# A change to a kernel

A Trainium2 kernel in raw Bass. Each change is traced through the code before it is run; then its result is given, and at the end why.

## The inputs

The reference program's inputs, by name, type and shape:

~~~text
L0_attn_x: float32 [4, 1024, 128]
L0_attn_W_Q: float32 [512, 128]
L0_attn_W_K: float32 [512, 128]
L0_attn_W_V: float32 [512, 128]
L0_attn_W_g_w: float32 [512, 128]
L0_attn_W_g_b: float32 [512]
L0_attn_W_O: float32 [128, 512]
L0_attn_decay_log: float32 [8]
L0_ffn_router_w: float32 [8, 128]
L0_ffn_w1: float32 [8, 256, 128]
L0_ffn_w2: float32 [8, 128, 256]
L1_attn_norm_w: float32 [128]
L1_attn_Win: float32 [128, 256]
L1_attn_b_in: float32 [256]
L1_attn_conv_w: float32 [256, 1, 4]
L1_attn_conv_b: float32 [256]
L1_attn_A: float32 [256, 16, 16]
L1_attn_Bm: float32 [256, 16, 1]
L1_attn_Cm: float32 [256, 1, 16]
L1_attn_Wout: float32 [256, 128]
L1_attn_b_out: float32 [128]
L1_ffn_router_w: float32 [128, 8]
L1_ffn_w1: float32 [8, 128, 512]
L1_ffn_b1: float32 [8, 512]
L1_ffn_w2: float32 [8, 512, 128]
L1_ffn_b2: float32 [8, 128]
L1_ffn_sw1: float32 [128, 512]
L1_ffn_sb1: float32 [512]
L1_ffn_sw2: float32 [512, 128]
L1_ffn_sb2: float32 [128]
~~~

## The kernel

This version passes the check below. Parts that the changes do not touch are left out, as marked.

~~~python
from contextlib import ExitStack
import numpy as np
import concourse.bass as bass
from concourse import mybir
F32 = mybir.dt.float32
U32 = mybir.dt.uint32
ALU = mybir.AluOpType
ACT = mybir.ActivationFunctionType
AX = mybir.AxisListType
P = 128
BATCH, SEQ, D = 4, 1024, 128
CHUNKS = SEQ // P
WIDE = BATCH * P
HEADS, DK = 8, 64
# ... lines 15 to 19 left out
def at(i, per_turn, k):
    return i * per_turn + k
def wide(ap, n=BATCH):
    return ap.rearrange("p (b f) -> p b f", b=n)
class Scope:
    def __init__(self, nc, ctx, name):
        self.nc, self.ctx, self.name = nc, ctx, name
    def sb(self, name, cols, parts=P):
        return self.ctx.enter_context(self.nc.sbuf_tensor(f"{self.name}_{name}", [parts, cols], F32))
    def bank(self, name):
        return self.ctx.enter_context(self.nc.psum_tensor(f"{self.name}_{name}", [P, 512], F32))
    def sem(self, name):
        return self.ctx.enter_context(self.nc.semaphore(f"{self.name}_{name}"))
TILES = BATCH * CHUNKS
EXPERTS = 8
HID0, HID1 = 256, 512
CAPACITY = int(np.ceil(2 * 1.25 * BATCH * SEQ / EXPERTS))
BIG = 3.0e38
GROUP = 2 * P
ROW = D + 1
# ... lines 40 to 50 stand in the diff
        self.mean, self.var, self.vpe, self.rstd, self.mhalf, self.apart, self.wide_var, self.both = (
            S.sb(n, TILES) for n in "mean var vpe rstd mhalf apart wide_var both".split())
    def of_chunk(self, dve, xs, i):
        for b in range(BATCH):
            last = dve.bn_stats(self.stats[:, bass.ds(i * 6 * BATCH + 6 * b, 6)], xs[:, bass.ds(i * WIDE + b * P, P)])
        return last
class Front:
    def __init__(self, S, ident, of, turns=2):
        self.ident, self.of = ident, of
        self.xn = [S.sb(f"xn{k}", WIDE) for k in range(turns)]
        self.turn = [S.bank(f"turn{k}") for k in range(turns)]
        self.filled, self.moments, self.rstd_ready, self.held = (
            S.sem(n) for n in "filled moments rstd_ready held".split())
# ... lines 64 to 68 left out
        for tiles in parts:
# ... lines 70 to 76 left out
        mean, var, vpe, apart = (t[:, tiles] for t in (self.of.mean, self.of.var, self.of.vpe, self.of.apart))
# ... lines 78 to 95 left out
    def transpose(self, pe, i, k):
        pe.wait_ge(self.normal, i + 1)
        for b in range(BATCH):
            mm = pe.transpose(self.turn[k][:, b * P:(b + 1) * P], self.xn[k][:, b * P:(b + 1) * P], self.ident[:, :])
# ... lines 100 to 107 stand in the diff
                                           for n in ("first_row", "weights_at"))
def attention_phase(nc, xs, of, x, wq, wk, wv, wg, bg, wo, decay_all, decay_pair, ident_d, lag_d, causal_d, tpos_d, left_d,
                    queue, results, coming, sorting, table, sorted_rows, router, rank, before,
# ... lines 111 to 119 stand in the diff
        best, next_best, top = (S.sb(n, BATCH) for n in "best next_best top".split())
        count, blocks, until = (S.sb(n, EXPERTS) for n in "count blocks until".split())
# ... lines 122 to 126 left out
        ident, lag, causal, tpos = S.sb("ident", P), S.sb("lag", P), S.sb("causal", P), S.sb("tpos", P)
# ... lines 128 to 149 left out
        front = Front(S, ident, of, 1)
        turn, stp = front.turn[0], S.bank("stp")
# ... lines 152 to 157 left out
        CLEAR, NOTHING = queue_view.shape[1] // CHUNKS, results_view.shape[1] // CHUNKS
        empty = S.sb("empty", CLEAR)
        zero = S.sb("zero", NOTHING)
        v4 = v1[:, :].rearrange("p (b h j) -> p b h j", b=BATCH, h=HEADS)
# ... lines 162 to 168 stand in the diff
        all_regions = sorted_rows[0:EXPERTS * REGION, :].rearrange("(e c p r) f -> c p e (r f)", e=EXPERTS, c=CHUNKS, p=P)
        NTABLES, NWEIGHTS = 8, 5
        LAST = CHUNKS - 1
        def of_pair(t, p):
# ... lines 173 to 179 stand in the diff
                if c == 1:
                    sp.wait_ge(s["loaded"], 16 * NWEIGHTS)
                sp.dma_start(xs[:, c * WIDE:(c + 1) * WIDE].rearrange("p (b f) -> p b f", b=BATCH),
# ... lines 183 to 194 stand in the diff
                for c in range(CHUNKS):
                    sp.dma_start(view[:, c * width:(c + 1) * width], blank[:, :]).then_inc(s["region_cleared"], 16)
            sp.wait_ge(s["region_cleared"], 16 * (3 * CHUNKS + 1))
            sp.wait_ge(s["coming_in"], 16 * len(coming))
        @block.scalar
        def _(act):
# ... lines 201 to 235 left out
            def rows_of(j):
# ... lines 237 to 249 stand in the diff
                    rows_of(i - 1)
                if not (last and p >= PAIRS - AHEAD_PAIRS):
                    evacuated(*target(i, p))
                if p == 1 and not last:
# ... lines 254 to 259 stand in the diff
                act.activation(mask[:, h * P:(h + 1) * P], lag[:, :], ACT.Exp,
# ... lines 261 to 264 left out
            act.activation(kpow[:, :], lg[:, 0:HEADS], ACT.Exp, scale=left[:, 0:1]).then_inc(s["tables"], 1)
            act.activation(gchunk[:, :], lg[:, HEADS:], ACT.Exp, scale=float(P)).then_inc(s["tables"], 1)
            act.wait_ge(s["gmul"], 2)
# ... lines 268 to 277 stand in the diff
            with act.Fori(0, LAST - 3) as k:
# ... lines 279 to 281 left out
            for p in range(1, PAIRS):
# ... lines 283 to 292 stand in the diff
            pool.memset(zero[:, :], 0.0).then_inc(s["zeroed"], 1)
# ... lines 294 to 309 stand in the diff
            def deviations(j):
                pool.wait_ge(s["sort"], at(j, SORT_STEPS, DEVIATING))
                pool.sem_inc(front.held, 1)
# ... lines 313 to 327 stand in the diff
                pool.sem_inc(front.held, 1)
# ... lines 329 to 335 stand in the diff
                pool.sem_inc(s["sent"], 1)
# ... lines 337 to 341 left out
            def step(i, p, last=False, sorts=True, sends=True, lands=True):
                if p == 1 and sorts:
                    deviations(i - 1)
                if not (last and p >= PAIRS - AHEAD_PAIRS):
                    decayed_queries(*target(i, p))
                if p == 1 and sends:
                    rows_kept(i - 2)
                if p == 2 and sends:
                    sent_off(i - 2, range(0, 3))
                if p == 3 and sends:
                    sent_off(i - 2, range(3, 6))
                if p == 0 and lands:
                    sent_off(i - 3, range(6, 8))
                    landed(i - 3)
# ... lines 356 to 362 left out
            step(1, 0, lands=False)
# ... lines 364 to 377 stand in the diff
                step(k + 3, 0)
            for p in range(1, PAIRS):
                step(LAST - 1, p)
            for p in range(PAIRS):
# ... lines 382 to 392 stand in the diff
            def token_columns(i):
# ... lines 394 to 436 left out
            def carried(i, p, first):
# ... lines 438 to 441 left out
                for b in range(BATCH):
                    cols = slice(p * WIDE + b * P, p * WIDE + (b + 1) * P)
                    for h in range(2):
                        rows = slice(h * DK, (h + 1) * DK)
# ... lines 446 to 457 stand in the diff
                mm.then_inc(s["sort_mm"], 1)
            def counted(j, bank=stp, within=WITHIN, totals=TOTALS):
                pe.wait_ge(s["sort"], at(j, SORT_STEPS, CHOSEN))
                pe.matmul(bank[:, within], before[:, :], either[:, :], start=True, stop=True)
# ... lines 462 to 468 stand in the diff
                    pe.wait_ge(s["yT"], at(i, 4, p))
# ... lines 470 to 495 left out
            def step(i, p, first=False, last=False, sorts=True, places=True):
                ahead_of = (i, p - 1) if p else (i - 1, PAIRS - 1)
                scores(i, p, first)
                carried(i, p, first)
                if not first and not (last and p):
                    new_state(*ahead_of, sorts, places)
                if not last:
                    keys_turned(i, p, first, sorts)
                ahead = not (last and p >= PAIRS - AHEAD_PAIRS)
                if ahead:
                    queries_keys(*target(i, p))
                if p == 1 and places:
                    if last:
                        pe.wait_ge(s["res"], at(i, 1, 1))
                    else:
                        pe.wait_ge(s["state"], at(i, 4, 5))
                    counted(i - 2)
                if p == 3 and sorts:
                    if last:
                        pe.wait_ge(s["put"], at(i - 2, PLACED, SUMS_READ))
                    else:
                        pe.wait_ge(s["state"], at(i, 4, 7))
                    logits_of(i - 1)
                if not first:
# ... lines 520 to 526 stand in the diff
                values(i, p)
                if ahead:
                    values_gates(*target(i, p))
                if p == 1 and not last:
                    pe.wait_ge(s["yT"], at(i, 4, 2))
                    token_columns(i + 1)
                if p == 2 and sorts:
                    pe.wait_ge(s["yT"], at(i, 4, 3))
                    rows_turned(i - 1)
                if p == 0 and not first:
                    pe.wait_ge(s["state"], at(i, 4, 4))
                    combined(i - 1)
# ... lines 539 to 546 left out
            step(0, 0, first=True, sorts=False, places=False)
# ... lines 548 to 554 stand in the diff
            step(2, 0, places=False)
# ... lines 556 to 576 left out
        def _(dve):
# ... lines 578 to 586 left out
            dve.tensor_tensor(tmp[:, :], tmp[:, :], dl[:, :], ALU.min).then_inc(s["decays"], 1)
# ... lines 588 to 591 left out
            dve.scalar_tensor_tensor(lg[:, :], dl[:, :], 0.0, tmp[:, :], ALU.min, ALU.subtract).then_inc(s["decays"], 1)
# ... lines 593 to 645 left out
                dve.tensor_tensor(apart, mean_even, mean_odd, ALU.subtract).then_inc(s["sort"], 1)
                dve.tensor_tensor(mean, mean_even, mean_odd, ALU.add).then_inc(s["sort"], 1)
                dve.tensor_tensor(var, var_even, var_odd, ALU.add).then_inc(s["sort"], 1)
                after(j, 4)
                dve.scalar_tensor_tensor(apart, apart, 0.25, apart, ALU.mult, ALU.mult).then_inc(s["sort"], 1)
                dve.tensor_scalar(mean, mean, 0.5, None, ALU.mult).then_inc(s["sort"], 1)
                after(j, 6)
                dve.scalar_tensor_tensor(var, var, 1.0 / D, apart, ALU.mult, ALU.add).then_inc(s["sort"], 1)
                after(j, 7)
                dve.tensor_scalar(vpe, var, LN_EPS, None, ALU.add).then_inc(s["sort"], 1)
# ... lines 656 to 659 left out
                dve.tensor_copy(gain[:, :], of.rstd[:, tiles]).then_inc(s["sort"], 1)
# ... lines 661 to 665 left out
                dve.tensor_reduce(best[:, :], by_token(values), AX.X, ALU.max).then_inc(s["sort"], 1)
                after(j, n + 1)
                dve.tensor_tensor(by_expert(eq), by_expert(values), spread(best), ALU.is_equal).then_inc(s["sort"], 1)
                after(j, n + 2)
                dve.tensor_tensor(by_expert(eq), by_expert(eq), RK, ALU.mult).then_inc(s["sort"], 1)
                after(j, n + 3)
                dve.tensor_reduce(top[:, :], by_token(eq), AX.X, ALU.max).then_inc(s["sort"], 1)
                after(j, n + 4)
                dve.tensor_tensor(by_expert(mask), by_expert(eq), spread(top), ALU.is_equal).then_inc(s["sort"], 1)
# ... lines 675 to 678 left out
                dve.tensor_copy(by_expert(logits), bank[:, cols].rearrange("p (b e) -> p e b", b=BATCH)).then_inc(s["sort"], 1)
            def chosen(j):
                after(j, LOGITS_READ)
                largest(j, LOGITS_READ, logits, best, first_mask)
                dve.scalar_tensor_tensor(rest[:, :], first_mask[:, :], -BIG, logits[:, :], ALU.mult, ALU.add
                                         ).then_inc(s["sort"], 1)
# ... lines 685 to 718 stand in the diff
                if not first and not (last and p):
                    kept_state(*ahead_of)
                masked(i, p)
                if p == 1 and not last:
                    dve.wait_ge(front.rstd_ready, 3 if sorts else 2)
# ... lines 724 to 735 stand in the diff
                if p == 1 and sorts:
                    shifts(i - 1)
                if p == 3 and sorts and not last:
                    chosen(i - 1)
# ... lines 740 to 748 left out
            for p in range(1, PAIRS):
                step(0, p, sorts=False, places=False)
                for c in (2 * p, 2 * p + 1):
# ... lines 752 to 758 stand in the diff
                step(1, p, places=False)
# ... lines 760 to 768 left out
            gated(LAST, PAIRS - 1)
# ... lines 770 to 779 stand in the diff
            def tabled(ins):
                done[0] += 1
                ins.then_inc(s["put"], 1)
                dve.wait_ge(s["put"], at(CHUNKS, PLACED, done[0]))
# ... lines 784 to 804 left out
            tabled(dve.tensor_scalar(offset[o, :], offset[o, :], float(EXPERTS * REGION), None, ALU.min))
# ... lines 806 to 815 stand in the diff
    chain(dve.tensor_reduce(best, by_expert(values), AX.X, ALU.max))
# ... lines 817 to 820 left out
def mixture_phase(nc, name, act_fn, W1, W2, ident, table, sorted_rows, results):
    with ExitStack() as ctx:
# ... lines 823 to 841 stand in the diff
        def _(sp):
            with sp.Fori(0, TABLE // BODY) as k:
# ... lines 844 to 850 stand in the diff
        @block.gpsimd
        def _(pool):
            pool.sem_inc(s["sent"], BODY)
            def sent_back(k, q):
                pool.wait_ge(s["outs"], at(k, BODY, q + 3))
                pool.sem_inc(s["held"], 1)
# ... lines 857 to 875 left out
        def _(pe):
            pe.sem_inc(s["hid"], 2)
            pe.sem_inc(s["outp"], 2)
            def turned(k, q):
# ... lines 880 to 886 stand in the diff
                pe.wait_ge(s["cols"], at(k, BODY, q + 3))
# ... lines 888 to 925 left out
        def _(dve):
            dve.sem_inc(s["cols"], 2)
            dve.sem_inc(s["outs"], 2)
            dve.sem_inc(s["rows_read"], BODY)
            def second_weights(k, q):
                e = dve.value_load(table.weights_at[0:1, bass.ds(k * BODY + q, 1)], min_val=0, max_val=(EXPERTS - 1) * HID0)
                dve.wait_ge(s["outp"], at(k, BODY, q + 1))
                dve.tensor_copy(w2[q % 2][:, :], W2[:, bass.ds(e, HID0)]).then_inc(s["w2_in"], 1)
            def columns_of(k, q, ahead=False):
                dve.wait_ge(s["turned"], at(k, BODY, q + 1))
                dve.wait_ge(s["hid"], at(k, BODY, q + 1))
# ... lines 937 to 949 stand in the diff
# ... lines 950 to 961 left out
IN_FLIGHT, KEPT_BACK = 3, 16
class Routing:
    def __init__(self, S, t):
        self.ident, self.before, self.R = S.sb("ident", P), S.sb("before", P), S.sb("router", EXPERTS)
        self.rank, self.place = S.sb("rank", EXPERTS), S.sb("place", EXPERTS)
        self.left, self.tpos = S.sb("left", 1), S.sb("tpos", CAPACITY // P)
        self.loads = [(self.ident, t["ident"]), (self.before, t["before"]), (self.R, t["router1"]),
                      (self.left, t["left"]), (self.tpos, t["tpos"][:, 0:CAPACITY // P])]
def routed_phase(nc, xs, of, queue_in, results, out, routing, w1, w2, b1, b2, sw1, sw2, sb1, sb2):
    with ExitStack() as ctx:
        S = Scope(nc, ctx, "routed")
        HB = HID1 // P
        NE = EXPERTS * TILES
        ident, before, R, left, tpos = routing.ident, routing.before, routing.R, routing.left, routing.tpos
        restart = S.sb("restart", 2 * NE)
        lane, steps = S.sb("lane", 1), S.sb("steps", CAPACITY // P)
        position = S.sb("position", CAPACITY // P)
        second_choice = S.sb("second_choice", SLOTS // P)
        taken = S.sb("taken", EXPERTS)
# ... lines 981 to 983 left out
        XN, XT = S.sb("XN", TILES * ROW), S.sb("XT", CHUNKS * WIDE)
# ... lines 985 to 988 left out
        best, second, w_a, w_b = (S.sb(n, TILES) for n in ("best", "second", "w_a", "w_b"))
        slot_f = S.sb("slot_f", 2 * TILES)
        slot = ctx.enter_context(nc.sbuf_tensor("routed_slot", [P, 2 * TILES], U32))
        target = ctx.enter_context(nc.sbuf_tensor("routed_target", [P, 2 * KEPT_BACK], U32))
# ... lines 993 to 996 left out
        hT = [S.sb(f"hT{k}", HB * WIDE) for k in range(2)]
        xc = [S.sb(f"xc{k}", WIDE) for k in range(2)]
        rows = [S.sb(f"rows{k}", 2 * ROW) for k in range(4)]
        cols = [S.sb(f"cols{k}", GROUP) for k in range(2)]
        outs = [S.sb(f"outs{k}", GROUP) for k in range(KEPT_BACK)]
        back = [XN, XT]
        front = Front(S, ident, of)
        banks = [S.bank(f"hid{k}") for k in range(4)]
        outp = [S.bank(f"outp{k}") for k in range(2)]
# ... lines 1006 to 1010 left out
        written = [S.sem(f"written{k}") for k in range(IN_FLIGHT)]
        shared_loads = [(SW1, sw1), (SW2, sw2), (SB1, sb1), (SB2, sb2)]
        late = [(W1, w1), (W2, w2), (B1, b1), (B2, b2)]
# ... lines 1014 to 1020 stand in the diff
        @block.sync
# ... lines 1022 to 1388 left out
POS = 16
GC = P // POS
GROUPS = D_IN // GC
HALVES = D_IN // P
# ... lines 1393 to 1401 left out
HALF = P // 2
ROWS = [slice(h * HALF, (h + 1) * HALF) for h in range(2)]
SET = 4
SETS = [slice(g, g + SET) for g in range(0, GROUPS, SET)]
# ... lines 1406 to 1409 left out
        self.own, self.ident, self.own_half = S.sb("own", GC), S.sb("ident", P), S.sb("own_half", GC // 2)
# ... lines 1411 to 1423 left out
    def laid(self, pool, q):
        shape = [P, SET, GC // 2, STATES]
        for row, table in ((self.b3, self.ab), (self.c3, self.ac)):
            last = pool.tensor_tensor(row[:, SETS[q], 1:1 + HALF].rearrange("p g (d s) -> p g d s", d=GC // 2),
                                      table[:, SETS[q], 0:STATES].unsqueeze(2).to_broadcast(shape),
                                      self.own_half[:, :].unsqueeze(1).unsqueeze(3).to_broadcast(shape), ALU.mult)
        return last
# ... lines 1431 to 1433 left out
def state_space_phase(nc, xs, of, powers, scratch, sorting, results):
    with ExitStack() as ctx:
        S = Scope(nc, ctx, "ssm")
        PAD = TAPS - 1
        ident, own, NW, WIN, BIN = powers.ident, powers.own, powers.NW, powers.WIN, powers.BIN
# ... lines 1439 to 1447 left out
        hn, hT = ([S.sb(f"{n}{k}", WIDE) for k in range(2)] for n in ("hn", "hT"))
        away, gain, shift = (S.sb(n, TILES) for n in ("away", "gain", "shift"))
        front = Front(S, ident, of, 0)
# ... lines 1451 to 1459 left out
                                      for k in range(AHEAD)] for n in range(4))
# ... lines 1461 to 1468 stand in the diff
        back_in = [S.sem(f"back_in{k}") for k in range(2)]
# ... lines 1470 to 1481 left out
        back = [turn_buf[:, k * CHUNKS * WIDE:(k + 1) * CHUNKS * WIDE] for k in range(2)]
        result_view = results.rearrange("(k b c p) f -> p k c b f", k=2, b=BATCH, p=P)
        ROUND = 16
        def on_act(n):
# ... lines 1486 to 1492 stand in the diff
                if c >= 2:
# ... lines 1494 to 1505 left out
        def _(pool):
            pool.tensor_tensor(b_own[:, :].rearrange("p (g d) -> p g d", g=GROUPS),
                               ab[:, :, STATES:STATES + 1].to_broadcast([P, GROUPS, GC]),
                               own[:, :].unsqueeze(1).to_broadcast([P, GROUPS, GC]), ALU.mult).then_inc(s["zeroed"], 1)
            pool.memset(u[:, :, :, 0:PAD], 0.0).then_inc(s["zeroed"], 1)
            pool.memset(g3[:, :, 0:POS - 1], 0.0).then_inc(s["zeroed"], 1)
# ... lines 1512 to 1528 stand in the diff
            for c in range(CHUNKS):
# ... lines 1530 to 1532 left out
            pool.wait_ge(s["lev_mm"], NT * LEVELS)
            pool.tensor_copy(c3[:, :, REACH:REACH + 1], ac[:, :, STATES:STATES + 1]).then_inc(s["zeroed"], 1)
            for i in range(CHUNKS):
# ... lines 1536 to 1542 stand in the diff
                    pool.wait_ge(s["y_mm"], g - AHEAD + 1)
# ... lines 1544 to 1832 left out
        @block.vector
# ... lines 1834 to 1845 stand in the diff
                dve.scalar_tensor_tensor(away[:, tiles], of.mean[:, tiles], -1.0, of.both[:, tiles], ALU.mult, ALU.mult
# ... lines 1847 to 1863 left out
                    dve.tensor_copy(c3[:, SETS[q], n:2 * n + HALF], src).then_inc(s["lev_c"], 1)
                else:
                    dve.tensor_copy(c3[:, SETS[q], n:2 * n], src[:, :, 0:n])
                    dve.tensor_copy(c3[:, SETS[q], AT_C:AT_C + HALF], src[:, :, n:n + HALF]).then_inc(s["lev_c"], 1)
# ... lines 1868 to 1918 left out
            for g in range(GROUPS):
                if g >= AHEAD:
                    dve.wait_ge(s["y_mm"], g - AHEAD + 1)
                dve.tensor_tensor(channel_form(expO[g % AHEAD], SUPER),
# ... lines 1923 to 1929 stand in the diff
                dve.wait_ge(s["w_mm"], n + 1)
                tiles = by_batch[:, b, 4 * part:4 * part + 4, :]
                dve.tensor_tensor(tiles, wide(pb[n % 2][:, :], 4), tiles, ALU.add).then_inc(s["w_out"], 1)
# ... lines 1933 to 1936 left out
def build(nc, t, out):
    with ExitStack() as ctx:
        xs = ctx.enter_context(nc.sbuf_tensor("xs", [P, CHUNKS * WIDE], F32))
# ... lines 1940 to 1946 stand in the diff
        with ExitStack() as until_spaced:
            powers = Powers(Scope(nc, until_spaced, "powers"), t)
            sorting = Sorting(Scope(nc, until_spaced, "sorting"))
            with ExitStack() as until_mixed:
                M = Scope(nc, until_mixed, "mixture")
                ident, rank, R = M.sb("ident", P), M.sb("rank", EXPERTS * TILES), M.sb("router", EXPERTS)
# ... lines 1953 to 2019 left out
~~~

## The check

Each version is built for the chip and then run in the instruction-level simulator with its race detector on. The run must end, and the outputs must be finite and agree with the reference within bounds. A version can fail by a data race, a semaphore race, a deadlock, NaN or inf, wrong values, a read of memory that it has not written, or a refusal by the build. The simulator fills memory that was never written with NaN and refuses most reads of bytes that still belong to an earlier tile.

## Change 1, to the kernel above

~~~diff
--- before.py
+++ after.py
@@ -40,11 +40,13 @@
 NOWHERE = 4.0 * BATCH * SEQ
 REGION = BATCH * SEQ
 SORTED_ROWS = EXPERTS * REGION + GROUP
+TAGGED = D + 2
 CHOICES = 2 * BATCH
 BLOCKS = 2 * BATCH * SEQ // GROUP + EXPERTS
 TABLE = BLOCKS + 4
+ROWS_MADE, COLUMNS_MADE, SPREAD, SORT_PARTS = 1, 2, 3, 3
 DEVIATING, SHIFTED, LOGITS_READ, CHOSEN, SORT_STEPS = 8, 10, 11, 23, 24
-SUMS_READ, PLACED = 3, 10
+WEIGHED, SUMS_READ, PLACED = 3, 6, 13
 class Statistics:
     def __init__(self, S):
         self.stats = S.sb("stats", 6 * TILES)
@@ -100,8 +102,7 @@
         mm.then_inc(self.turned, 1)
 class Sorting:
     def __init__(self, S):
-        self.place, self.apart = S.sb("place", EXPERTS), S.sb("apart", TILES)
-        self.w_a, self.w_b = S.sb("w_a", TILES), S.sb("w_b", TILES)
+        self.place = S.sb("place", EXPERTS)
 class BlockTable:
     def __init__(self, nc, ctx):
         self.first_row, self.weights_at = (ctx.enter_context(nc.sbuf_tensor(f"blocks_{n}", [P, TABLE], U32))
@@ -111,9 +112,11 @@
                     powers):
     with ExitStack() as ctx:
         S = Scope(nc, ctx, "attn")
-        xr, xrT = S.sb("xr", BATCH * ROW), S.sb("xrT", WIDE)
-        sent_rows = [S.sb(f"sent_rows{k}", BATCH * ROW) for k in range(2)]
-        ids, lane = S.sb("ids", CHOICES), S.sb("lane", 1)
+        xr, xrT = S.sb("xr", WIDE), S.sb("xrT", WIDE)
+        sent_rows = [S.sb(f"sent_rows{k}", BATCH * TAGGED) for k in range(2)]
+        tags, lane = S.sb("tags", 2 * CHOICES), S.sb("lane", 1)
+        apart, odds, whole = (S.sb(n, BATCH) for n in "apart odds whole".split())
+        vacant = S.sb("vacant", 4 * TAGGED)
         gain, shift = S.sb("gain", BATCH), S.sb("shift", BATCH)
         logits, eq, rest, first_mask, second_mask, either, incl, pos, restart = (
             S.sb(n, BATCH * EXPERTS) for n in "logits eq rest first_mask second_mask either incl pos restart".split())
@@ -162,7 +165,9 @@
         st4 = state[:, :].rearrange("p (q b j) -> p q b j", q=PAIRS, b=BATCH)
         NSETUP = 14
         NSORTED = 16 * CHOICES
-        rows4 = lambda t: t[:, 0:BATCH * ROW].rearrange("p (b f) -> p b f", f=ROW)
+        rows4 = lambda t: t[:, 0:BATCH * TAGGED].rearrange("p (b f) -> p b f", f=TAGGED)
+        tag3 = tags[:, :].rearrange("p (n f) -> p n f", f=2)
+        ids = tag3[:, :, 0]
         by_expert = lambda t: t[:, :].rearrange("p (e b) -> p e b", e=EXPERTS)
         by_token = lambda t: t[:, :].rearrange("p (e b) -> p b e", e=EXPERTS)
         LG, WITHIN, TOTALS = (slice(384 + k * 32, 416 + k * 32) for k in range(3))
@@ -173,7 +178,7 @@
             return t[:, p * WIDE:(p + 1) * WIDE]
         def target(i, p):
             return (i, p + AHEAD_PAIRS) if p + AHEAD_PAIRS < PAIRS else (i + 1, p + AHEAD_PAIRS - PAIRS)
-        block = ctx.enter_context(nc.Block())
+        block = ctx.enter_context(nc.Block(no_gpsimd_drain=True))
         @block.sync
         def _(sp):
             for c in range(CHUNKS):
@@ -183,12 +188,12 @@
                              x_view[:, c]).then_inc(s["x_loaded" if c else "first_in"], 16)
             for dst, src in coming:
                 sp.dma_start(dst[:, :], src).then_inc(s["coming_in"], 16)
-            sp.wait_ge(s["zeroed"], 3)
+            sp.wait_ge(s["zeroed"], 5)
             sp.dma_start(sorted_rows[EXPERTS * REGION:, :].rearrange("(p r) f -> p (r f)", p=P),
-                         empty[:, 0:2 * ROW]).then_inc(s["region_cleared"], 16)
+                         vacant[:, 0:2 * TAGGED]).then_inc(s["region_cleared"], 16)
             for c in range(CHUNKS):
                 sp.wait_ge(s["region_cleared"], 16 * (c + 1))
-                sp.dma_start(all_regions[c], empty[:, 0:4 * ROW].unsqueeze(1).to_broadcast([P, EXPERTS, 4 * ROW])
+                sp.dma_start(all_regions[c], vacant[:, :].unsqueeze(1).to_broadcast([P, EXPERTS, 4 * TAGGED])
                              ).then_inc(s["region_cleared"], 16)
             sp.wait_ge(s["region_cleared"], 16 * (CHUNKS + 1))
             for view, blank, width in ((queue_view, empty, CLEAR), (results_view, zero, NOTHING)):
@@ -237,13 +242,16 @@
                 act.wait_ge(s["sort"], at(j, SORT_STEPS, SHIFTED))
                 act.wait_ge(s["taken"], at(j, 3, 1))
                 for b in range(BATCH):
-                    last_row = act.activation(rows4(xr)[:, b, 0:D], xs[:, bass.ds(j * WIDE + b * P, P)], ACT.Identity,
+                    last_row = act.activation(xr[:, b * P:(b + 1) * P], xs[:, bass.ds(j * WIDE + b * P, P)], ACT.Identity,
                                               bias=shift[:, b:b + 1], scale=gain[:, b:b + 1])
                 last_row.then_inc(s["sort_cols"], 1)
             def sorted_columns(j):
                 act.wait_ge(s["sort_mm"], at(j, 3, 1))
                 act.activation(xrT[:, :], turn[:, :], ACT.Copy).then_inc(s["sort_cols"], 1)
-            def step(i, p, last=False, sorts=True):
+            def spread(j):
+                act.wait_ge(s["sort"], at(j, SORT_STEPS, SORT_STEPS))
+                act.activation(odds[:, :], apart[:, :], ACT.Exp).then_inc(s["sort_cols"], 1)
+            def step(i, p, last=False, sorts=True, weighs=True):
                 if not last:
                     weighted_keys(i, p)
                 if p == 2 and sorts:
@@ -254,6 +262,8 @@
                     token_columns(i + 1)
                 if p == 2 and sorts:
                     sorted_columns(i - 1)
+                if p == 0 and weighs:
+                    spread(i - 2)
             token_columns(0)
             act.wait_ge(s["decays"], 4)
             for h in range(HEADS):
@@ -268,10 +278,10 @@
             evacuated(0, 0, first=True)
             evacuated(0, 1)
             act.wait_ge(s["tables"], NSETUP)
-            step(0, 0, sorts=False)
+            step(0, 0, sorts=False, weighs=False)
             for p in range(1, PAIRS):
                 step(0, p, sorts=False)
-            step(1, 0)
+            step(1, 0, weighs=False)
             for p in range(1, PAIRS):
                 step(1, p)
             step(2, 0)
@@ -283,10 +293,10 @@
                 step(LAST - 1, p)
             for p in range(PAIRS):
                 step(LAST, p, True)
+            spread(LAST - 1)
             rows_of(LAST)
             sorted_columns(LAST)
-            act.wait_ge(s["sort"], at(LAST, SORT_STEPS, SORT_STEPS))
-            act.activation(sorting.w_b[:, :], sorting.apart[:, :], ACT.Exp).then_inc(s["decays"], 1)
+            spread(LAST)
         @block.gpsimd
         def _(pool):
             front.inverse_deviation(pool, (slice(0, BATCH),))
@@ -294,16 +304,19 @@
             pool.memset(empty[:, :], NOWHERE).then_inc(s["zeroed"], 1)
             pool.wait_ge(s["zeroed"], 2)
             pool.memset(empty[:, :].rearrange("p (r f) -> p r f", f=ROW)[:, :, 0:D], 0.0).then_inc(s["zeroed"], 1)
+            pool.memset(vacant[:, :], NOWHERE).then_inc(s["zeroed"], 1)
+            pool.wait_ge(s["zeroed"], 4)
+            pool.memset(rows4(vacant)[:, :, 0:D], 0.0).then_inc(s["zeroed"], 1)
             pool.memset(restart[:, :], 1.0).then_inc(s["zeroed"], 1)
-            pool.wait_ge(s["zeroed"], 4)
+            pool.wait_ge(s["zeroed"], 6)
             pool.memset(by_expert(restart)[:, :, 0:1], 0.0)
             pool.memset(ones[:, :], 1.0).then_inc(s["zeroed"], 1)
             pool.wait_ge(s["tables_in"], 16 * NTABLES)
             pool.tensor_scalar(sorting.place[:, :], tpos[:, 0:EXPERTS], -1.0, float(REGION), ALU.add, ALU.mult)
             pool.tensor_scalar(lane[:, :], left[:, :], -1.0, float(P - 1), ALU.mult, ALU.add)
-            pool.tensor_scalar(ids[:, :], tpos[:, 0:CHOICES], -1.0, float(SEQ), ALU.add, ALU.mult).then_inc(s["zeroed"], 1)
-            pool.wait_ge(s["zeroed"], 6)
-            pool.tensor_scalar(ids[:, :], ids[:, :], lane[:, 0:1], None, ALU.add).then_inc(s["zeroed"], 1)
+            pool.tensor_scalar(ids, tpos[:, 0:CHOICES], -1.0, float(SEQ), ALU.add, ALU.mult).then_inc(s["zeroed"], 1)
+            pool.wait_ge(s["zeroed"], 8)
+            pool.tensor_scalar(ids, ids, lane[:, 0:1], None, ALU.add).then_inc(s["zeroed"], 1)
             pool.sem_inc(s["taken"], 1)
             pool.sem_inc(s["sent"], 1)
             pool.wait_ge(s["tables"], NSETUP)
@@ -313,15 +326,18 @@
                 pool.tensor_tensor(of.rstd[:, bass.ds(j * BATCH, BATCH)], of.vpe[:, bass.ds(j * BATCH, BATCH)],
                                    of.mhalf[:, 0:BATCH], ALU.pow).then_inc(s["powed"], 1)
             def rows_kept(j, copies=sent_rows):
-                pool.wait_ge(s["sort_cols"], at(j, 2, 1))
+                pool.wait_ge(s["sort_cols"], at(j, SORT_PARTS, ROWS_MADE))
                 pool.sem_inc(front.held, 1)
                 for k in range(2):
-                    pool.tensor_copy(rows4(copies[k])[:, :, 0:D], rows4(xr)[:, :, 0:D])
-                    pool.tensor_copy(rows4(copies[k])[:, :, D:ROW], ids[:, k * BATCH:(k + 1) * BATCH].unsqueeze(2)
+                    pool.tensor_copy(rows4(copies[k])[:, :, 0:D], wide(xr[:, :]))
+                pool.wait_ge(s["put"], at(j, PLACED, WEIGHED))
+                pool.sem_inc(front.held, 1)
+                for k in range(2):
+                    pool.tensor_copy(rows4(copies[k])[:, :, D:TAGGED], tag3[:, k * BATCH:(k + 1) * BATCH]
                                      ).then_inc(s["taken"], 1)
                 pool.wait_ge(s["taken"], at(j, 3, 3))
                 pool.sem_inc(front.held, 1)
-                pool.tensor_scalar(ids[:, :], ids[:, :], float(P), None, ALU.add).then_inc(s["taken"], 1)
+                pool.tensor_scalar(ids, ids, float(P), None, ALU.add).then_inc(s["taken"], 1)
             def sent_off(j, which, copies=sent_rows, slots=slot):
                 pool.wait_ge(s["put"], at(j, PLACED, PLACED))
                 pool.wait_ge(s["region_cleared"], at(j, 16, 32))
@@ -329,7 +345,7 @@
                 for n in which:
                     k, b = divmod(n, BATCH)
                     pool.indirect_dma_start(sorted_rows, bass.IndirectOffsetOnAxis(slots[:, n:n + 1], 0),
-                                            copies[k][:, b * ROW:(b + 1) * ROW], None,
+                                            copies[k][:, b * TAGGED:(b + 1) * TAGGED], None,
                                             bounds_check=EXPERTS * REGION - 1, oob_is_err=False).then_inc(s["sorted"], 16)
             def landed(j):
                 pool.wait_ge(s["sorted"], at(j, NSORTED, NSORTED))
@@ -364,14 +380,14 @@
             pool.wait_ge(s["coming_in"], 16 * len(coming))
             powers.halved(pool).then_inc(s["zeroed"], 1)
             powers.first_vectors(pool)
-            pool.wait_ge(s["zeroed"], 8)
+            pool.wait_ge(s["zeroed"], 10)
             for p in range(1, PAIRS):
                 step(1, p, sends=False)
                 powers.laid(pool, 2 * p - 2)
                 powers.laid(pool, 2 * p - 1)
             step(2, 0, lands=False)
             powers.laid(pool, 6)
-            powers.laid(pool, 7)
+            powers.laid(pool, 7).then_inc(s["zeroed"], 1)
             with pool.Fori(0, LAST - 3) as k:
                 for p in range(1, PAIRS):
                     step(k + 2, p)
@@ -382,11 +398,12 @@
                 step(LAST, p, True)
             sent_off(LAST - 2, range(6, 8))
             landed(LAST - 2)
+            deviations(LAST)
             rows_kept(LAST - 1)
-            deviations(LAST)
             sent_off(LAST - 1, range(8))
             rows_kept(LAST, [kT[:, k * 2 * WIDE:(k + 1) * 2 * WIDE] for k in range(2)])
             sent_off(LAST, range(8), [kT[:, k * 2 * WIDE:(k + 1) * 2 * WIDE] for k in range(2)], last_slot)
+            pool.wait_ge(s["taken"], at(CHUNKS, 3, 1))
             pool.wait_ge(s["sorted"], NSORTED * CHUNKS)
         @block.tensor
         def _(pe):
@@ -446,12 +463,12 @@
                         pe.matmul(av[:, h * 512 + b * (DK + 1):h * 512 + (b + 1) * (DK + 1)], qd[rows, cols],
                                   st4[rows, p, b, :], start=(b == 0), stop=False, skip_group_check=True)
             def rows_turned(j):
-                pe.wait_ge(s["sort_cols"], at(j, 2, 1))
+                pe.wait_ge(s["sort_cols"], at(j, SORT_PARTS, ROWS_MADE))
                 for b in range(BATCH):
-                    mm = pe.transpose(turn[:, b * P:(b + 1) * P], xr[:, b * ROW:b * ROW + D], ident[:, :])
+                    mm = pe.transpose(turn[:, b * P:(b + 1) * P], xr[:, b * P:(b + 1) * P], ident[:, :])
                 mm.then_inc(s["sort_mm"], 1)
             def logits_of(j, bank=stp, cols=LG):
-                pe.wait_ge(s["sort_cols"], at(j, 2, 2))
+                pe.wait_ge(s["sort_cols"], at(j, SORT_PARTS, COLUMNS_MADE))
                 for b in range(BATCH):
                     mm = pe.matmul(bank[:, cols.start + b * EXPERTS:cols.start + (b + 1) * EXPERTS],
                                    xrT[:, b * P:(b + 1) * P], router[:, :], start=True, stop=True)
@@ -462,7 +479,7 @@
                 pe.matmul(bank[:, totals], ones[:, :], either[:, :], start=True, stop=True).then_inc(s["sort_mm"], 1)
             def keys_turned(i, p, first, sorts=True):
                 if p == 3 and sorts:
-                    pe.wait_ge(s["sort_cols"], at(i - 1, 2, 2))
+                    pe.wait_ge(s["sort_cols"], at(i - 1, SORT_PARTS, COLUMNS_MADE))
                 elif p == 2:
                     pe.wait_ge(s["xT"], at(i, 1, 2))
                 elif not first:
@@ -520,7 +537,7 @@
                     if last:
                         pe.wait_ge(s["yT"], at(i, 4, p))
                         if p == 3:
-                            pe.wait_ge(s["sort_cols"], at(i - 1, 2, 2))
+                            pe.wait_ge(s["sort_cols"], at(i - 1, SORT_PARTS, COLUMNS_MADE))
                     else:
                         pe.wait_ge(s["kd"], at(i, 4, p + 1))
                     outputs_turned(*ahead_of)
@@ -548,7 +565,7 @@
             for p in range(1, PAIRS):
                 step(0, p, sorts=False, places=False)
             step(1, 0, sorts=False, places=False)
-            pe.wait_ge(s["zeroed"], 5)
+            pe.wait_ge(s["zeroed"], 7)
             pe.wait_ge(s["coming_in"], 16 * len(coming))
             for p in range(1, PAIRS):
                 step(1, p, places=False)
@@ -685,34 +702,42 @@
                 after(j, LOGITS_READ + 6)
                 largest(j, LOGITS_READ + 6, rest, next_best, second_mask)
                 dve.tensor_tensor(either[:, :], first_mask[:, :], second_mask[:, :], ALU.add).then_inc(s["sort"], 1)
-                dve.tensor_tensor(sorting.apart[:, bass.ds(j * BATCH, BATCH)], next_best[:, :], best[:, :], ALU.subtract
-                                  ).then_inc(s["sort"], 1)
+                dve.tensor_tensor(apart[:, :], next_best[:, :], best[:, :], ALU.subtract).then_inc(s["sort"], 1)
+            def after_put(j, n):
+                dve.wait_ge(s["put"], at(j, PLACED, n))
+                dve.sem_inc(front.held, 1)
+            def weights_of(j):
+                dve.wait_ge(s["sort_cols"], at(j, SORT_PARTS, SPREAD))
+                dve.wait_ge(s["taken"], at(j, 3, 1))
+                dve.sem_inc(front.held, 1)
+                dve.tensor_scalar(whole[:, :], odds[:, :], 1.0, None, ALU.add).then_inc(s["put"], 1)
+                after_put(j, 1)
+                dve.reciprocal(tag3[:, 0:BATCH, 1], whole[:, :]).then_inc(s["put"], 1)
+                after_put(j, 2)
+                dve.tensor_tensor(tag3[:, BATCH:, 1], tag3[:, 0:BATCH, 1], odds[:, :], ALU.mult).then_inc(s["put"], 1)
             def placed(j, bank=stp, slots=slot):
-                def after_put(n):
-                    dve.wait_ge(s["put"], at(j, PLACED, n))
-                    dve.sem_inc(front.held, 1)
                 dve.wait_ge(s["sort_mm"], at(j, 3, 3))
                 dve.sem_inc(front.held, 1)
                 dve.tensor_tensor_scan(incl[:, :], restart[:, :], bank[:, TOTALS], 0.0, ALU.mult, ALU.add).then_inc(s["put"], 1)
-                after_put(1)
+                after_put(j, 4)
                 dve.tensor_tensor(pos[:, :], incl[:, :], bank[:, TOTALS], ALU.subtract).then_inc(s["put"], 1)
-                after_put(2)
+                after_put(j, 5)
                 dve.tensor_tensor(pos[:, :], pos[:, :], bank[:, WITHIN], ALU.add).then_inc(s["put"], 1)
-                after_put(3)
+                after_put(j, 6)
                 dve.tensor_tensor(by_expert(pos), by_expert(pos),
                                   sorting.place[:, :].unsqueeze(2).to_broadcast([P, EXPERTS, BATCH]), ALU.add
                                   ).then_inc(s["put"], 1)
-                after_put(4)
+                after_put(j, 7)
                 dve.tensor_tensor(sorting.place[:, :], sorting.place[:, :], by_expert(incl)[:, :, BATCH - 1], ALU.add
                                   ).then_inc(s["put"], 1)
                 dve.tensor_tensor(rest[:, :], pos[:, :], first_mask[:, :], ALU.mult).then_inc(s["put"], 1)
                 dve.tensor_tensor(eq[:, :], pos[:, :], second_mask[:, :], ALU.mult).then_inc(s["put"], 1)
-                after_put(7)
+                after_put(j, 10)
                 dve.tensor_reduce(slot_f[:, 0:BATCH], by_token(rest), AX.X, ALU.add).then_inc(s["put"], 1)
                 dve.tensor_reduce(slot_f[:, BATCH:], by_token(eq), AX.X, ALU.add).then_inc(s["put"], 1)
                 if slots is slot:
                     dve.wait_ge(s["sent"], at(j, 1, 1))
-                after_put(9)
+                after_put(j, 12)
                 dve.tensor_copy(slots[:, :], slot_f[:, :]).then_inc(s["put"], 1)
             def step(i, p, first=False, last=False, sorts=True, places=True):
                 ahead_of = (i, p - 1) if p else (i - 1, PAIRS - 1)
@@ -724,12 +749,13 @@
                     front.normalize(dve, xs, i + 1, 0)
                 if not first:
                     gated(*ahead_of)
-                if p == 1 and places:
-                    placed(i - 2)
                 if p == 3 and sorts:
                     logits_read(i - 1)
                 ahead = not (last and p >= PAIRS - AHEAD_PAIRS)
                 divided(i, p, (lambda k: feature(*target(i, p), k)) if ahead else (lambda k: None))
+                if p == 1 and places:
+                    weights_of(i - 2)
+                    placed(i - 2)
                 if p == 0 and not first:
                     added(i - 1)
                     moments(i - 1)
@@ -752,7 +778,7 @@
                     of.of_chunk(dve, xs, c).then_inc(s["stat"], 1)
             dve.wait_ge(s["stat"], CHUNKS)
             front.moments_of(dve, 2, slice(2 * BATCH, TILES))
-            dve.wait_ge(s["zeroed"], 7)
+            dve.wait_ge(s["zeroed"], 9)
             dve.wait_ge(s["coming_in"], 16 * len(coming))
             step(1, 0)
             for p in range(1, PAIRS):
@@ -770,10 +796,12 @@
             chosen(LAST - 1)
             added(LAST)
             moments(LAST)
+            weights_of(LAST - 1)
             placed(LAST - 1, proj[0])
             shifts(LAST)
             logits_read(LAST, proj[1])
             chosen(LAST)
+            weights_of(LAST)
             placed(LAST, proj[0], last_slot)
             o = slice(0, 1)
             done = [0]
@@ -806,10 +834,6 @@
             dve.tensor_copy(table.first_row[o, :], offset[o, :])
             tabled(dve.tensor_scalar(expert[o, :], expert[o, :], float(EXPERTS - 1), float(HID0), ALU.min, ALU.mult))
             dve.tensor_copy(table.weights_at[o, :], expert[o, :])
-            dve.wait_ge(s["decays"], 5)
-            tabled(dve.tensor_scalar(sorting.w_a[:, :], sorting.w_b[:, :], 1.0, None, ALU.add))
-            tabled(dve.reciprocal(sorting.w_a[:, :], sorting.w_a[:, :]))
-            dve.tensor_tensor(sorting.w_b[:, :], sorting.w_a[:, :], sorting.w_b[:, :], ALU.mult)
 def first_largest(dve, values, rank, best, eq, mask, chain):
     by_expert = lambda t: t.rearrange("p e n -> p n e")
     spread = lambda t: t.unsqueeze(1).to_broadcast([P, EXPERTS, TILES])
@@ -823,19 +847,20 @@
         S = Scope(nc, ctx, name)
         HB = HID0 // P
         BODY = 4
-        rows = [S.sb(f"rows{k}", 2 * ROW) for k in range(BODY)]
+        rows = [S.sb(f"rows{k}", 2 * TAGGED) for k in range(BODY)]
         cols = [S.sb(f"cols{k}", GROUP) for k in range(2)]
         w1, w2 = ([S.sb(f"{n}{k}", HID0) for k in range(2)] for n in ("w1", "w2"))
         hT = [S.sb(f"hT{k}", HB * GROUP) for k in range(2)]
         outs = [S.sb(f"outs{k}", GROUP) for k in range(BODY)]
-        index = S.sb("index", 2 * BODY)
+        tags = S.sb("tags", 4 * BODY)
         target = ctx.enter_context(nc.sbuf_tensor(f"{name}_target", [P, 2 * BODY], U32))
         turn, hid, outp = ([S.bank(f"{n}{k}") for k in range(2)] for n in ("turn", "hid", "outp"))
         s = {n: S.sem(n) for n in ("rows_read turned cols hid act outp outs w1_in w2_in sent held").split()}
         fetched, written = ([S.sem(f"{n}{k}") for k in range(BODY)] for n in ("fetched", "written"))
-        by_row = lambda t: t[:, :].rearrange("p (j f) -> p j f", f=ROW)
+        by_row = lambda t: t[:, :].rearrange("p (j f) -> p j f", f=TAGGED)
+        tag4 = tags[:, :].rearrange("p (q j f) -> p q j f", q=BODY, f=2)
         assert BLOCKS % BODY == 0 and TABLE % BODY == 0
-        block = ctx.enter_context(nc.Block())
+        block = ctx.enter_context(nc.Block(no_gpsimd_drain=True))
         def later(k, q, n):
             return k + (q + n) // BODY, (q + n) % BODY
         @block.sync
@@ -844,7 +869,7 @@
                 for q in range(BODY):
                     first = sp.value_load(table.first_row[0:1, bass.ds(k * BODY + q, 1)], min_val=0, max_val=EXPERTS * REGION)
                     sp.wait_ge(s["rows_read"], at(k, BODY, q + 1))
-                    sp.dma_start(by_row(rows[q]), sorted_rows[bass.ds(first, GROUP), :].rearrange("(j p) f -> p j f", p=P)
+                    sp.dma_start(by_row(rows[q]), sorted_rows[bass.ds(first, GROUP), :].rearrange("(p j) f -> p j f", p=P)
                                  ).then_inc(fetched[q], 16)
             for q in range(BODY):
                 sp.wait_ge(fetched[q], 16 * TABLE // BODY)
@@ -880,7 +905,7 @@
                 pe.wait_ge(fetched[q], at(k, 16, 16))
                 pe.wait_ge(s["cols"], at(k, BODY, q + 1))
                 for j in range(2):
-                    mm = pe.transpose(turn[q % 2][:, j * P:(j + 1) * P], rows[q][:, j * ROW:j * ROW + D], ident[:, :])
+                    mm = pe.transpose(turn[q % 2][:, j * P:(j + 1) * P], rows[q][:, j * TAGGED:j * TAGGED + D], ident[:, :])
                 mm.then_inc(s["turned"], 1)
             def hidden_of(k, q):
                 pe.wait_ge(s["w1_in"], at(k, BODY, q + 1))
@@ -937,13 +962,16 @@
                 if not ahead:
                     dve.wait_ge(s["outs"], at(k, BODY, q - 1))
                 dve.tensor_copy(cols[q % 2][:, :], turn[q % 2][:, 0:GROUP]).then_inc(s["cols"], 1)
-                dve.tensor_copy(index[:, 2 * q:2 * q + 2].unsqueeze(2), by_row(rows[q])[:, :, D:ROW]).then_inc(s["rows_read"], 1)
+                dve.tensor_copy(tag4[:, q], by_row(rows[q])[:, :, D:TAGGED]).then_inc(s["rows_read"], 1)
             def kept_of(k, q):
                 dve.wait_ge(s["outp"], at(k, BODY, q + 3))
                 dve.wait_ge(s["sent"], at(k, BODY, q + 1))
                 dve.wait_ge(s["rows_read"], at(k, BODY, q + 1 + BODY))
-                dve.tensor_copy(target[:, 2 * q:2 * q + 2], index[:, 2 * q:2 * q + 2])
-                dve.tensor_copy(outs[q][:, :], outp[q % 2][:, 0:GROUP]).then_inc(s["outs"], 1)
+                dve.tensor_copy(target[:, 2 * q:2 * q + 2], tag4[:, q, :, 0])
+                for j in range(2):
+                    kept = dve.tensor_scalar(outs[q][:, j * P:(j + 1) * P], outp[q % 2][:, j * P:(j + 1) * P],
+                                             tag4[:, q, j, 1:2], None, ALU.mult)
+                kept.then_inc(s["outs"], 1)
             second_weights(0, 0)
             second_weights(0, 1)
             columns_of(0, 0, True)
@@ -1014,7 +1042,7 @@
         by_tile = lambda t: t.rearrange("p (e n) -> p e n", e=EXPERTS)
         by_chunk = lambda t: t.rearrange("p (e b c) -> p b e c", e=EXPERTS, b=BATCH)
         by_row = lambda t: t.rearrange("p (n f) -> p n f", f=ROW)
-        block = ctx.enter_context(nc.Block())
+        block = ctx.enter_context(nc.Block(no_gpsimd_drain=True))
         out_view = out.rearrange("b (c p) f -> p c b f", p=P)
         result_view = results.rearrange("(k b c p) f -> p k c b f", k=2, b=BATCH, p=P)
         second_in = [(fetched[c % 4], 16 * (GROUPS_OUT // 4 + c // 4 + 1)) for c in range(CHUNKS)]
@@ -1461,8 +1489,8 @@
         h4 = H[:, :].rearrange("p (g b s) -> p g b s", g=GROUPS, b=BATCH)
         tw = TW[:, :].rearrange("p (g n) -> p g n", g=GROUPS)
         g3 = gsb[:, :].rearrange("p (g n) -> p g n", g=GROUPS)
-        s = {n: S.sem(n) for n in ("mixed stat wide_var lev_mm lev_b lev_c g_mm g_out "
-                                   "windows zeroed scalars hn hn_turned hT u_mm u v0 conv kept biased "
+        s = {n: S.sem(n) for n in ("added deviating lev_mm lev_b lev_c g_mm g_out "
+                                   "windows zeroed scalars hn hn_turned hT u_mm u v0 conv kept "
                                    "turn turn_act turn_dve expB xT xW x_mm x_out "
                                    "scan scanned square squared_b squared_c expO expT y_mm y_out "
                                    "w_mm w_out").split()}
@@ -1486,7 +1514,7 @@
             return n % 2 == 0
         def copies(n):
             return n // 2 + 1
-        block = ctx.enter_context(nc.Block())
+        block = ctx.enter_context(nc.Block(no_gpsimd_drain=True))
         @block.sync
         def _(sp):
             for c in range(CHUNKS):
@@ -1512,17 +1540,14 @@
             pool.memset(h4[:, :, :, 0:1], 0.0).then_inc(s["zeroed"], 1)
             def mixed(c):
                 pool.wait_ge(back_in[c % 2], 32 * (c // 2 + 1))
-                tiles, chunk = slice(c * BATCH, (c + 1) * BATCH), slice(c * WIDE, (c + 1) * WIDE)
-                for k, weight in enumerate((sorting.w_a, sorting.w_b)):
-                    pool.tensor_tensor(wide(back[k][:, chunk]), wide(back[k][:, chunk]),
-                                       weight[:, tiles].unsqueeze(2).to_broadcast([P, BATCH, P]), ALU.mult
-                                       ).then_inc(s["mixed"], 1)
+                chunk = slice(c * WIDE, (c + 1) * WIDE)
                 for k in range(2):
-                    pool.wait_ge(s["mixed"], 4 * c + 2 + k)
-                    pool.tensor_tensor(xs[:, chunk], xs[:, chunk], back[k][:, chunk], ALU.add).then_inc(s["mixed"], 1)
+                    if k:
+                        pool.wait_ge(s["added"], 2 * c + 1)
+                    pool.tensor_tensor(xs[:, chunk], xs[:, chunk], back[k][:, chunk], ALU.add).then_inc(s["added"], 1)
             def deviations(c):
                 tiles = slice(c * BATCH, (c + 1) * BATCH)
-                pool.wait_ge(s["wide_var"], c + 1)
+                pool.wait_ge(s["deviating"], 2 * c + 2)
                 pool.tensor_tensor(of.both[:, tiles], of.wide_var[:, tiles], of.mhalf[:, tiles], ALU.pow)
                 front.power(pool, c, tiles)
             mixed(0)
@@ -1536,7 +1561,7 @@
                 xc = xs[:, i * WIDE:(i + 1) * WIDE]
                 pool.wait_ge(s["kept"], i + 1)
                 pool.tensor_tensor(wide(xc), wide(xc), BOUT[:, :].unsqueeze(1).to_broadcast([P, BATCH, D]),
-                                   ALU.add).then_inc(s["biased"], 1)
+                                   ALU.add).then_inc(s["added"], 1)
             pool.wait_ge(s["windows"], 16 * (GC + 1))
             for g in range(GROUPS):
                 if g >= AHEAD:
@@ -1834,12 +1859,12 @@
         def _(dve):
             def stated(c):
                 tiles = slice(c * BATCH, (c + 1) * BATCH)
-                dve.wait_ge(s["mixed"], 4 * c + 4)
-                of.of_chunk(dve, xs, c).then_inc(s["stat"], 1)
-                dve.wait_ge(s["stat"], c + 1)
+                dve.wait_ge(s["added"], 2 * c + 2)
+                of.of_chunk(dve, xs, c).then_inc(s["deviating"], 1)
+                dve.wait_ge(s["deviating"], 2 * c + 1)
                 front.moments_of(dve, c, tiles)
                 dve.tensor_scalar(of.wide_var[:, tiles], of.var[:, tiles], 1.0 + RMS_EPS, RMS_EPS * LN_EPS, ALU.mult,
-                                  ALU.add).then_inc(s["wide_var"], 1)
+                                  ALU.add).then_inc(s["deviating"], 1)
             def scaled_means(c):
                 tiles = slice(c * BATCH, (c + 1) * BATCH)
                 dve.wait_ge(front.rstd_ready, c + 1)
@@ -1923,7 +1948,7 @@
                                   expanded(c3[:, g, 1:1 + REACH].rearrange("p (n s) -> p n s", n=SUPER)),
                                   own_block(SUPER), ALU.mult).then_inc(s["expO"], 1)
             turns(2, third_turn)
-            dve.wait_ge(s["biased"], CHUNKS)
+            dve.wait_ge(s["added"], 3 * CHUNKS)
             by_batch = xs[:, :].rearrange("p (c b f) -> p b c f", b=BATCH, f=P)
             for n in range(2 * BATCH):
                 b, part = n // 2, n % 2
@@ -1940,7 +1965,7 @@
         of = Statistics(Scope(nc, ctx, "norm"))
         queue_in = nc.dram_tensor("queue_in", (SLOTS, ROW), F32, kind="Internal").ap()
         results = nc.dram_tensor("results", (2 * BATCH * SEQ, D), F32, kind="Internal").ap()
-        sorted_rows = nc.dram_tensor("sorted_rows", (SORTED_ROWS, ROW), F32, kind="Internal").ap()
+        sorted_rows = nc.dram_tensor("sorted_rows", (SORTED_ROWS, TAGGED), F32, kind="Internal").ap()
         mixed = nc.dram_tensor("mixed", (2 * BATCH * SEQ, D), F32, kind="Internal").ap()
         scratch = nc.dram_tensor("responses", (GC * GROUPS * (POS - 1 + REACH),), F32, kind="Internal").ap()
         routing = Routing(Scope(nc, ctx, "routing"), t)
~~~

### Trace

1. The diff, hunk by hunk.
 - Constants: `TAGGED` = 130, `SORT_PARTS` = 3, `WEIGHED`/`SUMS_READ`/`PLACED` = 3/6/13.
 - `Sorting` loses `apart`, `w_a` and `w_b`.
 - Attention buffers: `xr` has 512 columns, `sent_rows` 520; new `tags` (16), `apart`/`odds`/`whole` (4 each) and `vacant` (520). Views `tag3` and `ids` are added.
 - All the printed blocks take `no_gpsimd_drain=True`.
 - Sync: clears `sorted_rows` from `vacant`, waits `zeroed` 5.
 - ACT: `xr` layout, new `spread`, `sort_cols` in threes.
 - Pool: two memsets, `zeroed` renumbered, `rows_kept` waits for weights, `deviations(LAST)` earlier, last wait on `taken`.
 - PE: `sort_cols` indices, `xr` slices, `zeroed` 7.
 - DVE: `weights_of`, `placed` renumbered and moved after `divided`, the final weight block removed.
 - Mixture: rows of 130, `(p j)` order, `tag4`, scaled outputs.
 - State space: `added` and `deviating` replace four semaphores; the multiplies go.
 - Build: `sorted_rows` is 130 wide.

2. Count of `zeroed`: zero 1, empty 2, its rows 3, vacant 4, its rows 5, restart 6, ones 7, ids 8, ids plus lane 9, halved 10, laid 11. The sync wait at 5 covers both vacant memsets. PE's 7 covers `ones`, DVE's 9 covers `ids`, pool's 10 covers `halved`. Each matches its old meaning two higher.

3. Shapes of the clearing. `REGION`/(8·128) = 4 rows per partition, and 4·130 = 520 is the whole of `vacant`. The tail has 256 rows, 2 per partition, 260 columns. `rows4(vacant)` views 4·130, so columns 128 and 129 keep 16384. Every source byte is written before the DMA.

4. Does `put` count to 13? `weights_of` gives 1, 2, 3. In `placed`: scan 4, subtract 5, add WITHIN 6, add place 7, place update 8, `rest` 9, `eq` 10, reductions 11 and 12, copy 13. The waits 4, 5, 6, 7, 10, 12 each name the producer just needed. The bank is last read at 6 = `SUMS_READ`. After eight chunks the count is 104, where `tabled` starts with `at(CHUNKS, PLACED, done[0])`.

5. Does `sort_cols` keep its order? ACT does `rows_of(i - 1)` and `sorted_columns(i - 1)` in step (i, 2), and `spread(i - 2)` in step (i, 0). Chunk 0: rows 1, columns 2 in step 1; spread 3 in step (2, 0), the first with `weighs`. A middle chunk, 3: 10 and 11 in step 4, 12 in step (5, 0). End: step (7, 0) does spread(5), step (7, 2) rows and columns of 6, then `spread(LAST - 1)` = 21, rows 22, columns 23, spread 24. All printed waits use the new stride.

6. Can `apart` or `odds` be overwritten too soon? `chosen(j)` writes `apart` only after DVE passed `weights_of(j - 1)`, which waited for SPREAD of j - 1; for the tail, `weights_of(LAST - 1)` stands before `chosen(LAST)`. `spread(j)` writes `odds` after the 24th `sort` of j. DVE issued that after `after_put(j - 1, 4)`, which is past the third operation that read `odds`. Both are ordered.

7. Is `tags` safe between DVE and pool? `weights_of(j)` waits `taken` 3j+1: the ids addition of j - 1 has finished (for j = 0 the initial `sem_inc`, with `zeroed` 9 covering the bytes). Pool reads after `put` 13j+3; its copies bring `taken` to 3j+2 and 3j+3, it waits for 3j+3 and adds 128 to give 3j+4. Both planes are ordered. The copies are [P,4,2] to [P,4,2] at columns 128 and 129.

8. Does the new dependence close a cycle? In step i = 2: ACT finishes spread(0) in (2, 0), needing `chosen(0)` from DVE step (1, 3). DVE does `divided(2, 1)`, then `weights_of(0)` and `placed(0)`. Pool does `deviations(1)`, `decayed_queries`, then `rows_kept(0)`, released by `weights_of(0)`. ACT's `rows_of(1)` in (2, 2) waits for that. `divided(2, 1)` needs PE's values of step 1, and PE issues `counted(0)` before them, needing only `state` 13, which the earlier `kept_state` is to supply. No loop arises in the printed order.

9. The bank `stp`: `placed` now reads it later, so can PE write it in step (i, 2) meanwhile? The Trainium skill's page PSUM — Partial Sum Buffer says accesses by two engines to one bank and quadrant collide whatever the columns. `new_state(*ahead_of, sorts, places)` is the next writer, and its waits are left out. In the last step the printed wait is `put` at `SUMS_READ` before `logits_of`. The `places` argument is consistent with such a wait, but the line is not printed.

10. The tail. DVE: `moments(LAST)`, `weights_of(LAST - 1)`, `placed`, `shifts(LAST)`. Pool: `deviations(LAST)`, then `rows_kept(LAST - 1)`. Deviations need only moments, rows_kept needs `weights_of(6)`, which needs ACT's spread(6) and so `chosen(6)`, already issued. `weights_of(LAST)` waits `taken` 22, made by `rows_kept(6)`. The tail moves forward.

11. `sent_rows` reuse: `rows_kept(i - 2)` in p = 1 follows `landed(i - 3)` in p = 0; in the tail `landed(LAST - 2)` precedes. The last copies go to `kT` slices of 1024 columns, of which 520 are used. Plain `xr` copies carry no increment, but the later tag copies do; the PSUM page calls the GpSimd queue strict FIFO, and the GPSIMD page warns only of cross-partition reads between cores, while these copies stay within partitions.

12. Without the drain, what may pool leave unfinished in attention? `taken` to 25 covers the last ids addition; `sorted` covers the DMAs; `laid` comes before all those on the same queue. The ends of pool in the mixture, routed and state-space blocks are left out or not decisive here, so nothing printed shows an escaped write.

13. Mixture: `(p j)` gives partition p rows 2p and 2p+1; each row carries its own index and weight, so permuting rows is harmless. `tags` has 16 = 4·2·2 columns. For block n, `columns_of` waits `outs` n - 1; with the initial 2 that means block n - 4 is kept, the last reader of slot q. `kept_of` waits for the tag copy by `rows_read`. `tensor_scalar` takes one PSUM input and a [P,1] SBUF scalar, legal on VectorE. The second half carries the `outs` increment. Vacant rows scale by 16384, finite, and their target 16384 exceeds 8191.

14. Values: 1/(1+e) and e/(1+e) with e = exp(second - best), as before, now applied in the mixture's `kept_of`. `results` thus arrives weighted, and state space only adds.

15. State space: `added` goes to 2c+1 and 2c+2 per chunk, 16 after the mixing, then 8 bias additions give 24 = `3 * CHUNKS`. The second addition to `xs` waits for the first. `deviating` goes to 2c+1 after the statistics, 2c+2 after `wide_var`; each comes from DVE alone, in order, and pool waits for 2c+2. First and last chunks: 2 and 16.

16. Space: attention grows by roughly 2.1 KiB for `vacant`, less 384 bytes from `Sorting`; the total cannot be formed from the printed lines.

17. Forecast: the counts, orders and layouts agree throughout. The riskiest access is the moved read of `stp` in `placed`; the symbol `SUMS_READ`, set to the sixth `put`, closes it wherever PE waits on it, and the tag write is closed by `dve.wait_ge(s["taken"], at(j, 3, 1))`. A pass is expected, with a race after the dropped drain the leading alternative.

Verdict before the run: it passes the check (chance of passing: 79 in 100).

### Result

The version passed the check. It also gave the right result on a Trainium2 chip.

## Why change 1 passed

A near version failed with a data race:

~~~text
RaceCondition: Single-core race (core 0)
WRITE(moe0_w11) without proper synchronization with prior op WRITE(attn_tags) which is Pool instruction #176, but this WRITE is only synchronized with Pool instructions through #175.
Prior Instruction I-968 :  PL TensorScalarPtr out=[dt.float32@attn_tags_set:[[16, 128], [2, 8]]] in=[dt.float32@attn_tags_set:[[16, 128], [2, 8]], 128] op0=AluOpType.add reverse0=False op1=AluOpType.bypass reverse1=False apply_transpose=False is_tensor_scalar_addr=False is_scalar_tensor_tensor=False is_tensor_tensor_scan=False negate_second_output=False  update:S[attn_taken]++1
[cut]
~~~

From that version to this one:

~~~diff
--- before.py
+++ after.py
@@ -404,4 +404,5 @@
             rows_kept(LAST, [kT[:, k * 2 * WIDE:(k + 1) * 2 * WIDE] for k in range(2)])
             sent_off(LAST, range(8), [kT[:, k * 2 * WIDE:(k + 1) * 2 * WIDE] for k in range(2)], last_slot)
+            pool.wait_ge(s["taken"], at(CHUNKS, 3, 1))
             pool.wait_ge(s["sorted"], NSORTED * CHUNKS)
         @block.tensor
~~~

The easiest place to break was the end of the Pool stream in attention. The change builds the block with `nc.Block(no_gpsimd_drain=True)`. By that name, and by the message, the block's end no longer drains Pool, so each late Pool write needs a wait or an explicit drain that covers it.

The last `rows_kept` ends with `pool.tensor_scalar(ids, ids, float(P), None, ALU.add).then_inc(s["taken"], 1)`. The two tag copies before it are waited for by `taken` at `at(j, 3, 3)`, and the row sends by `sorted`. Nothing else printed waits for that final addition. `taken` starts at 1 and gains 3 per chunk, so after eight chunks it is 25, which is `at(CHUNKS, 3, 1)`. The line `pool.wait_ge(s["taken"], at(CHUNKS, 3, 1))` therefore waits for exactly that write.

The near version lacks only this line. Its message names the pair: I-968, the add of 128 on `attn_tags` with `update:S[attn_taken]++1`, against a later write of `moe0_w11`, ordered with Pool only through #175 while the addition is #176. That `moe0_w11` reuses the bytes of `attn_tags` is likely.

The rule, that a later write must be ordered after the earlier one's completion, comes from the message. The near version on a chip: not run.

The trace in hindsight. Step 12 decided it: "`taken` to 25 covers the last ids addition". Recounted, 1 + 3·8 = 25, and the near version's race is exactly that write without the wait. Step 17 ranked the `stp` read as riskiest, though it did name a race after the dropped drain as the alternative.

One clause of step 8 is false: `counted(0)` does not need "only `state` 13", since its first line, `pe.wait_ge(s["sort"], at(j, SORT_STEPS, CHOSEN))`, also waits for `chosen(0)`. DVE issues that in step (1, 3), so the step's conclusion stands. Step 9 rested on the left-out waits of `new_state`; the simulator pass settles that its race detector saw no conflict on `stp`, and the chip run gave the right result. Step 12 left the ends of the other blocks' Pool streams open, and step 16 could not form the space total; the pass settles both for this version in the simulator and the build.

To carry over. When a change removes a block-end drain for one engine, list the last reads and writes of that engine's compute instructions and check that each is covered before another tensor may take the bytes: by its own increment or that of a later compute instruction of that engine, which something waits for, or by an explicit drain; that engine's DMAs need a check of their own, here the wait on `sorted`.
